# Moving the last three second-layernorm normalisations of the attention pipeline from GpSimd to the Vector engine

A Trainium2 kernel in raw Bass, reviewed for correctness before it was run.

## The reference

~~~python
import numpy as np
import jax
import jax.numpy as jnp
def _softmax(x, axis=-1):
    return jax.nn.softmax(x, axis=axis)
def _gelu(x):
    return jax.nn.gelu(x, approximate=True)
def _silu(x):
    return jax.nn.silu(x)
def _sigmoid(x):
    return jax.nn.sigmoid(x)
def _layernorm(x, axis=-1, eps=1e-05):
    m = jnp.mean(x, axis=axis, keepdims=True)
    v = jnp.var(x, axis=axis, keepdims=True)
    return (x - m) / jnp.sqrt(v + eps)
def _scatter_add(tgt, idx, src, axis=0):
    return tgt.at[idx].add(src)
def _segment_sum(src, seg, n):
    return jax.ops.segment_sum(src, seg, n)
kernel_name = 'mk_sandwich_d1_jaxref_r8_7fdab2'
def setup_inputs(seed: int=0):
    np.random.seed(seed)
    _w = jnp.asarray
    def _L0_attn_setup():
        import jax, jax.numpy as jnp
        import numpy as np
        B, T, C, R = (8, 128, 128, 64)
        EPS = 1e-05
        key = jax.random.key(seed)
        ks = jax.random.split(key, 8)
        x = jax.random.normal(ks[0], (B, T, C), dtype=jnp.float32)
        W_attn = jax.random.normal(ks[1], (3 * C, C), dtype=jnp.float32) * 0.02
        W_proj = jax.random.normal(ks[2], (C, C), dtype=jnp.float32) * 0.02
        lora_attn_A = jax.random.normal(ks[3], (C, R), dtype=jnp.float32) * 0.02
        lora_attn_B = jax.random.normal(ks[4], (R, 3 * C), dtype=jnp.float32) * 0.02
        lora_proj_A = jax.random.normal(ks[5], (C, R), dtype=jnp.float32) * 0.02
        lora_proj_B = jax.random.normal(ks[6], (R, C), dtype=jnp.float32) * 0.02
        bn_gamma = jnp.ones((3 * C,), dtype=jnp.float32)
        bn_beta = jnp.zeros((3 * C,), dtype=jnp.float32)
        return {'x': x, 'W_attn': W_attn, 'W_proj': W_proj, 'lora_attn_A': lora_attn_A, 'lora_attn_B': lora_attn_B, 'lora_proj_A': lora_proj_A, 'lora_proj_B': lora_proj_B, 'bn_gamma': bn_gamma, 'bn_beta': bn_beta}
    _L0_attn_in = _L0_attn_setup()
    def _L0_ffn_setup():
        import jax, jax.numpy as jnp
        import numpy as np
        E = 16
        F_C = 2.0
        D = 128
        I = 4 * D
        IS = 2 * D
        B, S = (4, 128)
        key = jax.random.key(seed)
        ks = jax.random.split(key, 8)
        w = 0.02
        return {'hidden_states': jax.random.normal(ks[0], (B, S, D), dtype=jnp.float32), 'gate_w': jax.random.normal(ks[1], (E, D), dtype=jnp.float32) * w, 'Wg': jax.random.normal(ks[2], (E, I, D), dtype=jnp.float32) * w, 'Wu': jax.random.normal(ks[3], (E, I, D), dtype=jnp.float32) * w, 'Wd': jax.random.normal(ks[4], (E, D, I), dtype=jnp.float32) * w, 'Sg': jax.random.normal(ks[5], (IS, D), dtype=jnp.float32) * w, 'Su': jax.random.normal(ks[6], (IS, D), dtype=jnp.float32) * w, 'Sd': jax.random.normal(ks[7], (D, IS), dtype=jnp.float32) * w}
    _L0_ffn_in = _L0_ffn_setup()
    _d = {'L0_attn_x': _L0_attn_in['x'], 'L0_attn_W_attn': _L0_attn_in['W_attn'], 'L0_attn_W_proj': _L0_attn_in['W_proj'], 'L0_attn_lora_attn_A': _L0_attn_in['lora_attn_A'], 'L0_attn_lora_attn_B': _L0_attn_in['lora_attn_B'], 'L0_attn_lora_proj_A': _L0_attn_in['lora_proj_A'], 'L0_attn_lora_proj_B': _L0_attn_in['lora_proj_B'], 'L0_attn_bn_gamma': _L0_attn_in['bn_gamma'], 'L0_attn_bn_beta': _L0_attn_in['bn_beta'], 'L0_ffn_gate_w': _L0_ffn_in['gate_w'], 'L0_ffn_Wg': _L0_ffn_in['Wg'], 'L0_ffn_Wu': _L0_ffn_in['Wu'], 'L0_ffn_Wd': _L0_ffn_in['Wd'], 'L0_ffn_Sg': _L0_ffn_in['Sg'], 'L0_ffn_Su': _L0_ffn_in['Su'], 'L0_ffn_Sd': _L0_ffn_in['Sd']}
    _x0 = _d['L0_attn_x']
    _d['L0_attn_x'] = jax.random.normal(jax.random.fold_in(jax.random.key(seed), 1), (16, 256, 128), dtype=_x0.dtype)
    del _x0
    return _d
def reference(L0_attn_x, L0_attn_W_attn, L0_attn_W_proj, L0_attn_lora_attn_A, L0_attn_lora_attn_B, L0_attn_lora_proj_A, L0_attn_lora_proj_B, L0_attn_bn_gamma, L0_attn_bn_beta, L0_ffn_gate_w, L0_ffn_Wg, L0_ffn_Wu, L0_ffn_Wd, L0_ffn_Sg, L0_ffn_Su, L0_ffn_Sd):
    def _L0_attn_ref(x, W_attn, W_proj, lora_attn_A, lora_attn_B, lora_proj_A, lora_proj_B, bn_gamma, bn_beta):
        import jax, jax.numpy as jnp
        import numpy as np
        B, T, C, R = (8, 128, 128, 64)
        EPS = 1e-05
        Bb, Tt, Cc = x.shape
        Wm_attn = W_attn + (lora_attn_A @ lora_attn_B).reshape(W_attn.shape)
        xa = jnp.einsum('btc,dc->btd', x, Wm_attn)
        mean = xa.mean(axis=(0, 1))
        var = xa.var(axis=(0, 1))
        xa = (xa - mean) * jax.lax.rsqrt(var + EPS) * bn_gamma + bn_beta
        q, k, v = jnp.split(xa, 3, axis=-1)
        scale = 1.0 / jnp.sqrt(jnp.asarray(Cc, dtype=x.dtype))
        att = jnp.einsum('btc,bsc->bts', q, k) * scale
        causal = jnp.tril(jnp.ones((Tt, Tt), dtype=bool))
        att = jnp.where(causal[None, :, :], att, -jnp.inf)
        att = jax.nn.softmax(att, axis=-1)
        y = jnp.einsum('bts,bsc->btc', att, v)
        y = jnp.einsum('btc,dc->btd', y, W_proj)
        Wm_proj = W_proj + (lora_proj_A @ lora_proj_B).reshape(W_proj.shape)
        y = jnp.einsum('btc,dc->btd', y, Wm_proj)
        return y
    def _L0_ffn_ref(hidden_states, gate_w, Wg, Wu, Wd, Sg, Su, Sd):
        import jax, jax.numpy as jnp
        import numpy as np
        E = 16
        F_C = 2.0
        D = 128
        I = 4 * D
        IS = 2 * D
        B, S = (4, 128)
        b, s, d = hidden_states.shape
        T = b * s
        C = int(T * F_C / E)
        flat_x = hidden_states.reshape(T, d)
        logits = flat_x @ gate_w.T
        scores = jax.nn.softmax(logits, axis=-1).T
        topk_weight, topk_idx = jax.lax.top_k(scores, C)
        xg = flat_x[topk_idx]
        g = jnp.einsum('ecd,eid->eci', xg, Wg)
        u = jnp.einsum('ecd,eid->eci', xg, Wu)
        h = jax.nn.gelu(g, approximate=False) * u
        eo = jnp.einsum('eci,edi->ecd', h, Wd)
        eo = eo * topk_weight[..., None]
        flat_out = jnp.zeros_like(flat_x).at[topk_idx.reshape(-1)].add(eo.reshape(-1, d))
        out = flat_out.reshape(b, s, d)
        sg = hidden_states @ Sg.T
        su = hidden_states @ Su.T
        shared = jax.nn.gelu(sg, approximate=False) * su @ Sd.T
        return out + shared
    x = L0_attn_x
    x = x + _layernorm(_L0_attn_ref(_layernorm(x, axis=-1), L0_attn_W_attn, L0_attn_W_proj, L0_attn_lora_attn_A, L0_attn_lora_attn_B, L0_attn_lora_proj_A, L0_attn_lora_proj_B, L0_attn_bn_gamma, L0_attn_bn_beta), axis=-1)
    x = x + _layernorm(_L0_ffn_ref(_layernorm(x, axis=-1), L0_ffn_gate_w, L0_ffn_Wg, L0_ffn_Wu, L0_ffn_Wd, L0_ffn_Sg, L0_ffn_Su, L0_ffn_Sd), axis=-1)
    return x
_drawn_inputs = setup_inputs
def setup_inputs(seed=0):
    import zlib
    import numpy as np
    out = dict(_drawn_inputs(seed))
    spreads = {'L0_attn_bn_gamma': (1.0, 0.2), 'L0_attn_bn_beta': (0.0, 0.1)}
    factors = {}
    for name, (base, spread) in spreads.items():
        noise = np.random.default_rng([zlib.crc32(name.encode()), seed]).standard_normal(out[name].shape)
        drawn = base * np.exp(spread * noise) if base else spread * noise
        out[name] = jnp.asarray(drawn.astype(out[name].dtype))
    for name, factor in factors.items():
        out[name] = (out[name] * factor).astype(out[name].dtype)
    return out
~~~

## The kernel before

This version passed the check below.

Parts that the change does not touch are left out, as marked.

~~~python
from contextlib import ExitStack
import concourse.bass as bass
from concourse import mybir
F32 = mybir.dt.float32
BF16 = mybir.dt.bfloat16
F16 = mybir.dt.float16
I32 = mybir.dt.int32
ALU = mybir.AluOpType
ACT = mybir.ActivationFunctionType
AX = mybir.AxisListType.X
P = 128
EPS = 1e-5
MASKED = -1.0e30
ds = bass.ds
def pipeline(eng, body, steps, lo, hi, turn=2):
    for n in range(lo):
        body(n // turn, n % turn)
    with eng.Fori(lo // turn, hi // turn) as h:
        for k in range(turn):
            body(h, k)
    for n in range(hi, steps):
        body(n // turn, n % turn)
# ... lines 23 to 30 left out
def build(nc, x, low_rank_in, attn_w_in, ffn_w_in, w_experts, out):
    TOK = x.shape[0]
    D = x.shape[1]
    NT = TOK // P
    B = TOK // 256
    R = low_rank_in.shape[0]
    E = w_experts.shape[0]
    CAP = TOK * 2 // E
    NS = CAP // P
    IC = w_experts.shape[2] // (3 * P)
    GU = 2 * IC * P
    SC = (ffn_w_in.shape[1] - E) // (3 * P)
    NG = TOK // 512
    NCH = TOK // P
    ROW = D + E
    DIGITS = 15
    FOUR_BIT = 21
    LEFT = (2 * DIGITS - 2 - FOUR_BIT) // 2 + 1
    UPPER = DIGITS - 8
    SCALE = float(D) ** -0.5
    W_UP = 64.0
    assert D == P and CAP == 512 and E * 8 == P and NCH * E == 512 and NG * 2 == DIGITS + 1
    table = nc.dram_tensor("token_table", [TOK, ROW], F32, kind="Internal").ap()
    acc = nc.dram_tensor("ffn_sum", [TOK, D], F32, kind="Internal").ap()
    with ExitStack() as ctx:
        def sb(name, shape, dt=F32):
            return ctx.enter_context(nc.sbuf_tensor(name, shape, dt))
        def sem(name):
            return ctx.enter_context(nc.semaphore(name))
        bank = [ctx.enter_context(nc.psum_tensor(f"bank{i}", [P, 512], F32)) for i in range(8)]
# ... lines 61 to 123 left out
        stat2 = sb("stat2", [P, 2, 2, 6])
        mv2 = sb("mv2", [P, 2, 2, 2])
        veps2 = sb("veps2", [P, 2, 4])
        rstd2 = sb("rstd2", [P, 2, 4])
        xr = sb("xr", [P, 2, 2, D])
        xrT = sb("xrT", [P, 2, 256])
        ffn_w = sb("ffn_w", [P, 3 * SC * P + E])
# ... lines 131 to 221 left out
        f_var = sem("f_var")
        norm_pow = sem("norm_pow")
        xr_less_mean = sem("xr_less_mean")
        xr_ready = sem("xr_ready")
        xr_stored = [sem(f"xr_stored{i}") for i in range(2)]
        xr_turned = sem("xr_turned")
        xrT_ready = sem("xrT_ready")
        xrT_kept = [sem(f"xrT_kept{i}") for i in range(2)]
# ... lines 230 to 246 left out
        sh_out_copied = sem("sh_out_copied")
        sh_stored = [sem(f"sh_stored{i}") for i in range(2)]
        rank_dve = sem("rank_dve")
        rank_pe = sem("rank_pe")
        rank_act = sem("rank_act")
        gu_loaded = [sem(f"gu_loaded{i}") for i in range(2)]
        down_loaded = [sem(f"down_loaded{i}") for i in range(2)]
        gu_hi_ready = sem("gu_hi_ready")
        gu_lo_ready = sem("gu_lo_ready")
        started_ready = sem("started_ready")
        looked_up = sem("looked_up")
        idx_step = sem("idx_step")
        gathered = [sem(f"gathered{i}") for i in range(2)]
        xg_turned = sem("xg_turned")
        xgT_hi_ready = sem("xgT_hi_ready")
        xgT_lo_ready = sem("xgT_lo_ready")
        kept = sem("kept")
        gate_done = sem("gate_done")
        up_done = sem("up_done")
        gelu_done = sem("gelu_done")
        hid_done = sem("hid_done")
        eo_done = sem("eo_done")
        tail_done = sem("tail_done")
        tail_scaled = sem("tail_scaled")
        eo_scaled = sem("eo_scaled")
        scattered = [sem(f"scattered{i}") for i in range(2)]
        sum_loaded = [sem(f"sum_loaded{i}") for i in range(4)]
        fin_step = sem("fin_step")
        fin_var = sem("fin_var")
        fin_pow = sem("fin_pow")
        fin_shift = sem("fin_shift")
        fin_normed = sem("fin_normed")
        fin_ready_pool = sem("fin_ready_pool")
        fin_ready_dve = sem("fin_ready_dve")
        stored = sem("stored")
        PER_MAX, PER_IDX = 3, 4
        SOFT = ((0, 3 * NT // 4), (3 * NT // 4, NT))
        SOFT_STEP = B + 3
        A_STEPS, A_LO, A_HI = B + 7, 8, B - 2
        E_TURN, E_LO, E_HI = 4, 4, E - 4
        x_v = x.rearrange("(t q) d -> q t d", q=P)
        out_v = out.rearrange("(t q) d -> q t d", q=P)
        acc_v = acc.rearrange("(t q) d -> q t d", q=P)
        table_v = table.rearrange("(t q) r -> q t r", q=P)
        acc_sb = xT[:, :].rearrange("p (t d) -> p t d", d=D)
        def normed(g, i, width):
            return xn[:, ds(g, 1), i, 0:width].rearrange("p a d -> p (a d)")
        block = ctx.enter_context(nc.Block())
        @block.sync
        def _(sp):
            for g in range(NG):
                if g >= 4:
                    sp.wait_ge(x_loaded[g % 4], 16 * (g // 4))
                sp.dma_start(x_sb[:, 4 * g:4 * g + 4, :], x_v[:, 4 * g:4 * g + 4, :]).then_inc(x_loaded[g % 4], 16)
            for e in range(2):
                sp.dma_start(w_gu[:, e, :], w_experts[e, :, 0:GU]).then_inc(gu_loaded[e], 16)
            for e in range(2):
                sp.dma_start(w_down[:, e, :], w_experts[e, :, GU:]).then_inc(down_loaded[e], 16)
            def load_now(n, k):
                need(sp, vals_done, n - 1)
                sp.dma_start(xT_now[:, k, :], xT[:, ds(256 * n, 256)]).then_inc(xT_now_loaded[k], 16)
            def body(h, k):
                if s := stage(h, k, -1, B):
                    load_now(s[0], s[2])
                if s := stage(h, k, 4, B):
                    n, _, kk = s
                    sp.wait_ge(xr_ready, n + 1)
                    sp.dma_start(table_v[:, ds(2 * n, 2), 0:D], xr[:, kk, :, :]).then_inc(xr_stored[kk], 16)
                if s := stage(h, k, 5, B):
                    n, _, kk = s
                    sp.wait_ge(xrT_ready, n + 1)
                    sp.dma_start(xT[:, ds(256 * n, 256)], xrT[:, kk, :]).then_inc(xrT_kept[kk], 16)
            sp.wait_ge(xT_ready, NG)
            load_now(0, 0)
            pipeline(sp, body, A_STEPS, A_LO, A_HI)
            for p in range(2):
                sp.wait_ge(soft_dve[p], 5)
            sp.dma_start(table_v[:, :, D:ROW], score[:, :, :]).then_inc(score_stored, 16)
            sp.wait_ge(score_stored, 16)
# ... lines 326 to 355 left out
            for g in range(NG):
                sp.wait_ge(fin_ready_pool, g + 1)
                sp.wait_ge(fin_ready_dve, g + 1)
                sp.dma_start(out_v[:, 4 * g:4 * g + 4, :], x_sb[:, 4 * g:4 * g + 4, :]).then_inc(stored, 16)
            sp.wait_ge(stored, 16 * NG)
        @block.gpsimd
        def _(pool):
# ... lines 363 to 377 left out
                                             fill=MASKED, base=0, pattern=[[-1, P]], channel_multiplier=1))
            step(nc.gpsimd.memset(ones16[:], 1.0))
            nc.gpsimd.memset(ones[:], 1.0).then_inc(consts_ready, 1)
            def first(h, k):
                if s := stage(h, k, 0, NG):
                    g = s[0]
                    pool.wait_ge(ln1_var, g + 1)
                    need(pool, ln1_done_act, 2 * (g - 1))
                    nc.gpsimd.tensor_tensor(rstd[:, k, :], veps[:, k, :], neg_half[:, :],
                                            ALU.pow).then_inc(ln1_rstd, 1)
            pipeline(pool, first, NG, 2, NG)
            pool.wait_ge(fold_dve, 6)
            nc.gpsimd.tensor_tensor(bn[:, 4, :], bn[:, 3, :], neg_half[:, 0:3], ALU.pow).then_inc(fold_pow, 1)
            step(nc.gpsimd.affine_select(out=before[:, :], in_=ones16[:, :], compare_op=ALU.is_gt, fill=0.0, base=0,
                                         pattern=[[1, P]], channel_multiplier=-1))
            step(nc.gpsimd.memset(shift[:], 0.0))
            step(diagonal(shift[:, :], 1.0, 1))
            step(nc.gpsimd.memset(differ[:], 0.0))
            step(diagonal(differ[:, :], 1.0, 0))
            step(diagonal(differ[:, :], -1.0, 1))
            step(nc.gpsimd.memset(same_expert[:], 0.0))
            for off in range(-(P // E) + 1, P // E):
                step(diagonal(same_expert[:, :], 1.0, E * off))
            step(nc.gpsimd.iota(digits[:], pattern=[[0, DIGITS + 1], [1, 3]], base=1, channel_multiplier=0))
            step(nc.gpsimd.iota(digit_shift[:], pattern=[[-2, DIGITS + 1], [0, 3]], base=2 * DIGITS - 2,
                                channel_multiplier=0))
            step(nc.gpsimd.iota(place_shift[:, 0, :, :], pattern=[[-2, DIGITS], [0, 3]], base=2 * DIGITS - 2 - FOUR_BIT,
                                channel_multiplier=0))
            step(nc.gpsimd.iota(place_shift[:, 1, :, :], pattern=[[2, DIGITS], [0, 3]], base=FOUR_BIT - 2 * DIGITS + 2,
                                channel_multiplier=0))
            step(nc.gpsimd.memset(four[:], 4.0))
            step(nc.gpsimd.iota(slot_row[:], pattern=[[1, CAP]], base=0, channel_multiplier=0,
                                allow_small_or_imprecise_dtypes=True))
            step(nc.gpsimd.iota(slot_col[:], pattern=[[P, NS], [0, 32]], base=0, channel_multiplier=1,
                                allow_small_or_imprecise_dtypes=True))
            step(nc.gpsimd.memset(scan_keep[:], 1.0))
            step(nc.gpsimd.memset(scan_keep[:, :, 0:1], 0.0))
            nc.gpsimd.memset(rank_steps[:, :, 32:33], 1.0).then_inc(consts_ready, 1)
            def body(h, k):
                if s := stage(h, k, 4, B):
                    n, hh, kk = s
                    pool.wait_ge(norm_var, n + 2)
                    need(pool, xr_turned, n - 1)
                    need(pool, xr_stored[kk], 16 * hh)
                    nc.gpsimd.tensor_tensor(xr[:, kk, :, :], x_sb[:, ds(2 * n, 2), :],
                                            mv2[:, 1 - kk, :, 0:1].to_broadcast([P, 2, D]),
                                            ALU.subtract).then_inc(xr_less_mean, 1)
                    pool.wait_ge(xr_less_mean, n + 1)
                    pool.wait_ge(norm_pow, n + 2)
                    nc.gpsimd.tensor_tensor(xr[:, kk, :, :], xr[:, kk, :, :],
                                            rstd2[:, 1 - kk, 2:4].unsqueeze(2).to_broadcast([P, 2, D]),
                                            ALU.mult).then_inc(xr_ready, 1)
                if s := stage(h, k, 2, B + 2):
                    n, _, kk = s
                    if not isinstance(n, int) or n < B:
                        pool.wait_ge(f_squared, 2 * n + 2)
                    need(pool, norm_pow, n - 1)
                    pool.sem_inc(pool_waited, 1)
                    nc.gpsimd.tensor_scalar(veps2[:, kk, 0:2], square_sum[:, kk, :], 1.0 / D, EPS, ALU.mult,
                                            ALU.add).then_inc(f_var, 1)
                    pool.wait_ge(f_var, n + 1)
                    pool.wait_ge(norm_var, n + 1)
                    need(pool, xr_ready, n - 2)
                    nc.gpsimd.tensor_tensor(rstd2[:, kk, :], veps2[:, kk, :], neg_half[:, :],
                                            ALU.pow).then_inc(norm_pow, 1)
            pipeline(pool, body, A_STEPS, A_LO, A_HI)
            with pool.Fori(0, NG // 2) as h:
                for k in range(2):
                    g = 2 * h + k
                    for c in range(SC):
                        pool.wait_ge(sh_gelu, SC * g + c + 1)
                        pool.wait_ge(sh_up, SC * g + c + 1)
                        nc.gpsimd.tensor_tensor(shid[:, k, c, :], sgelu[:, c, :], sup[:, c, :],
                                                ALU.mult).then_inc(sh_hid, 1)
            def gather(s):
                n, _, k4 = s
                k = k4 % 2
                pool.wait_ge(score_stored, 16)
                pool.wait_ge(idx_step, PER_IDX * (n + 1))
# ... lines 457 to 463 left out
            def scatter(s):
                n, h, k4 = s
                k, pair = k4 % 2, 2 * h + k4 // 2
                for g in range(2):
                    pool.wait_ge(sh_stored[g], 16 * (NG // 2))
                tail = isinstance(n, int) and n == E - 1
                if not tail:
                    pool.wait_ge(eo_scaled, 2 * (n + 1))
                if k == 0:
                    need(pool, scattered[1], 16 * NS * pair)
                else:
                    pool.wait_ge(scattered[0], 16 * NS * (pair + 1))
                pool.sem_inc(pool_waited, 1)
# ... lines 477 to 487 left out
            for b in range(2):
                pool.wait_ge(xr_stored[b], 16 * (B // 2))
            gather((0, 0, 0))
            gather((1, 0, 1))
            pipeline(pool, experts, E + 1, E_LO, E_HI, E_TURN)
            def last(h, k):
# ... lines 494 to 499 left out
                if s := stage(h, k, 1, NG):
                    g = s[0]
                    pool.wait_ge(fin_normed, 4 * g + 2)
                    t = ds(4 * g, 2)
                    nc.gpsimd.tensor_tensor(x_sb[:, t, :], x_sb[:, t, :], acc_sb[:, t, :],
                                            ALU.add).then_inc(fin_ready_pool, 1)
            pipeline(pool, last, NG + 1, 2, NG)
        @block.tensor
        def _(pe):
            pe.wait_ge(consts_ready, 1)
            def prepare(part):
# ... lines 511 to 516 left out
                elif part == 1:
# ... lines 518 to 522 left out
                    nc.tensor.transpose(bank[6][:, 0:P], wmp[:, :], ident[:, :]).then_inc(prep_pe, 1)
                else:
                    pe.wait_ge(prep_act, 4)
                    for j in range(3):
# ... lines 527 to 531 left out
            for g in range(NG):
                pe.wait_ge(ln1_done, 2 * g + 2)
                pe.wait_ge(ln1_done_act, 2 * g + 2)
                if g >= 2:
                    pe.wait_ge(xT_ready, g - 1)
                for part in (("turn", "moments") if g < NG - 1 else ("moments", "turn")):
                    for j in range(4):
                        if part == "turn":
                            last = nc.tensor.transpose(bank[g % 2][:, j * P:(j + 1) * P], xn[:, g, j, 0:D],
                                                       ident[:, :])
                        else:
                            last = nc.tensor.matmul(bank[2][:, 0:D + 1], xn[:, g, j, 0:D], xn[:, g, j, :],
                                                    start=g == 0 and j == 0, stop=g == NG - 1 and j == 3)
                    if part == "turn":
                        last.then_inc(ln1_turned, 1)
# ... lines 547 to 570 left out
            def body(h, k):
# ... lines 572 to 601 left out
                if s := stage(h, k, 5, B):
                    n, _, kk = s
                    pe.wait_ge(xr_ready, n + 1)
                    need(pe, xrT_ready, n)
                    for j in range(2):
                        last = nc.tensor.transpose(bank[6][:, j * P:(j + 1) * P], xr[:, kk, j, :], ident[:, :])
                    last.then_inc(xr_turned, 1)
                if s0:
                    n, hh, kk = s0
                    if isinstance(n, int) and n == 0:
                        pe.wait_ge(fold_dve, 17)
                    pe.wait_ge(xT_now_loaded[kk], 16 * (hh + 1))
                    need(pe, vals_copied, n)
                    for j in range(2):
# ... lines 616 to 769 left out
        def _(act):
# ... lines 771 to 806 left out
            def body(h, k):
# ... lines 808 to 827 left out
                if s := stage(h, k, 5, B):
                    n, hh, kk = s
                    act.wait_ge(xr_turned, n + 1)
                    need(act, logits_done, n - 1)
                    need(act, xrT_kept[kk], 16 * hh)
                    nc.scalar.activation(xrT[:, kk, :], bank[6][:, 0:256], ACT.Copy).then_inc(xrT_ready, 1)
                if s := stage(h, k, 2, B):
# ... lines 835 to 837 left out
                    for j in range(2):
                        need(act, f_squared, 2 * n + j)
                        nc.scalar.activation(squares[:, :], f[:, kk, j, :], ACT.Square,
                                             accum_out=square_sum[:, kk, j:j + 1]).then_inc(f_squared, 1)
                if isinstance(h, int) and 2 * h + k == SOFT_STEP:
                    soft_exponents(0)
            def soft_exponents(p):
# ... lines 845 to 858 left out
            def shared(h, k):
# ... lines 860 to 867 left out
                if s := stage(h, k, 1, NG):
                    g, hh, kk = s
                    act.wait_ge(sh_out_done, g + 1)
                    need(act, sh_stored[kk], 16 * hh)
                    nc.scalar.activation(sout[:, kk, :, :], bank[5][:, :].rearrange("p (j d) -> p j d", d=D),
                                         ACT.Copy).then_inc(sh_out_copied, 1)
# ... lines 874 to 917 left out
        def _(dve):
# ... lines 919 to 921 left out
            def stats(h, j, k):
                g = 4 * h + j
                dve.wait_ge(x_loaded[j], 16 * (h + 1))
                for i in range(4):
                    nc.vector.bn_stats(stat[:, k, i, :],
                                       x_sb[:, ds(4 * g + i, 1), :].rearrange("p a d -> p (a d)")).then_inc(ln1_step, 1)
                dve.wait_ge(ln1_step, 2 + LN1 * g + 4)
                dve.sem_inc(dve_waited, 1)
                for i in range(4):
                    nc.vector.bn_aggr(mv[:, k, i, :], stat[:, k, i, :]).then_inc(ln1_step, 1)
                before_this = not isinstance(g, int) or g >= 1
                if before_this:
                    shift_and_norm(g - 1, 1 - k, 0)
# ... lines 935 to 938 left out
            def shift_and_norm(g, k, i):
                if i == 0:
                    dve.wait_ge(ln1_rstd, g + 1)
                    need(dve, ln1_done_act, 2 * (g - 1))
                    nc.vector.scalar_tensor_tensor(out=shiftm[:, k, :], in0=mv[:, k, :, 0], scalar=-1.0,
                                                   in1=rstd[:, k, :], op0=ALU.mult, op1=ALU.mult).then_inc(ln1_shift, 1)
                nc.vector.tensor_scalar(normed(g, i, D), x_sb[:, ds(4 * g + i, 1), :].rearrange("p a d -> p (a d)"),
                                        mv[:, k, i, 0:1], rstd[:, k, i:i + 1], ALU.subtract,
                                        ALU.mult).then_inc(ln1_done, 1)
            for g in range(4):
                stats(0, g, g % 2)
# ... lines 950 to 955 left out
            nc.vector.scalar_tensor_tensor(out=p2T[:, :], in0=p2T_mean[:, :].to_broadcast([P, D]), scalar=-1.0 / D,
                                           in1=p2T_raw[:, :], op0=ALU.mult, op1=ALU.add).then_inc(fold_mean, 1)
            for i in range(2):
                shift_and_norm(NG - 1, (NG - 1) % 2, i)
            dve.wait_ge(moments_done, 1)
            nc.vector.tensor_scalar(gram[:, :], bank[2][:, 0:D + 1], 1.0 / TOK, None, ALU.mult).then_inc(fold_dve, 1)
            dve.wait_ge(fold_pe, 1)
            dve.wait_ge(prep_act, 6)
            nc.vector.tensor_tensor(wgram[:, :], bank[3][:, 0:384], wmT[:, :], ALU.mult).then_inc(fold_dve, 1)
            dve.wait_ge(fold_pe, 2)
            nc.vector.tensor_copy(bn[:, 0, :], bank[4][:, 0:3]).then_inc(fold_dve, 1)
            dve.wait_ge(fold_dve, 3)
            nc.vector.tensor_tensor(bn[:, 1, :], bn[:, 0, :], bn[:, 0, :], ALU.mult).then_inc(fold_dve, 1)
            dve.wait_ge(fold_pe, 3)
            dve.wait_ge(fold_dve, 4)
            nc.vector.tensor_tensor(bn[:, 2, :], bank[5][:, 0:3], bn[:, 1, :], ALU.subtract).then_inc(fold_dve, 1)
            dve.wait_ge(fold_dve, 5)
            nc.vector.tensor_scalar(bn[:, 3, :], bn[:, 2, :], 0.0, EPS, ALU.max, ALU.add).then_inc(fold_dve, 1)
            dve.wait_ge(fold_pow, 1)
            nc.vector.tensor_tensor(bn[:, 5, :], bn[:, 4, :], gamma[:, :], ALU.mult).then_inc(fold_dve, 1)
            dve.wait_ge(fold_dve, 7)
            for j in range(2):
                nc.vector.tensor_scalar(wns[:, j, :], wn[:, j, :], bn[:, 5, j:j + 1], None, ALU.mult).then_inc(fold_dve, 1)
            nc.vector.tensor_tensor(bn[:, 6, :], bn[:, 0, :], bn[:, 5, :], ALU.mult).then_inc(fold_dve, 1)
            nc.vector.tensor_scalar(wns[:, 2, :], wn[:, 2, :], bn[:, 5, 2:3], None, ALU.mult).then_inc(fold_dve, 1)
            dve.wait_ge(fold_dve, 10)
            nc.vector.tensor_tensor(bn[:, 7, :], beta[:, :], bn[:, 6, :], ALU.subtract).then_inc(fold_dve, 1)
            dve.wait_ge(fold_dve, 12)
            nc.vector.tensor_copy(bv_wide[:, :], bn[:, 7, 2:3].to_broadcast([P, P])).then_inc(fold_dve, 1)
# ... lines 985 to 991 left out
            dve.wait_ge(fold_dve, 17)
            def body(h, k):
                if s := stage(h, k, 1, B):
                    n, _, kk = s
                    dve.wait_ge(exp_done, 2 * n + 2)
                    need(dve, f_ready, 2 * (n - 1))
                    nc.vector.reciprocal(rsums[:, kk, :], psums[:, kk, :]).then_inc(rsums_done, 1)
                if s := stage(h, k, 0, B):
                    n, _, kk = s
                    dve.wait_ge(scores_done, n + 1)
                    for j, (lo, hi) in enumerate(((0, P), (P, 384))):
                        nc.vector.tensor_reduce(top[:, kk, j:j + 1], bank[1 + kk][:, lo:hi], AX,
                                                ALU.max).then_inc(max_step, 1)
                    dve.wait_ge(max_step, PER_MAX * n + 2)
                    nc.vector.tensor_scalar(nbias[:, kk, :], top[:, kk, :], -SCALE, None, ALU.mult).then_inc(max_step, 1)
                if s := stage(h, k, 2, B):
                    n, _, kk = s
                    dve.wait_ge(f_done, n + 1)
                    dve.wait_ge(rsums_done, n + 1)
                    for j in range(2):
                        nc.vector.scalar_tensor_tensor(
                            out=f[:, kk, j, :], in0=bank[5][:, j * D:(j + 1) * D], scalar=rsums[:, kk, j:j + 1],
                            in1=outw[:, 1, :], op0=ALU.mult, op1=ALU.add).then_inc(f_ready, 1)
                if s := stage(h, k, 3, B):
                    n, _, kk = s
                    dve.wait_ge(norm_pow, n + 1)
                    for j in range(2):
                        xt = x_sb[:, ds(2 * n + j, 1), :].rearrange("p a d -> p (a d)")
                        nc.vector.scalar_tensor_tensor(out=xt, in0=f[:, kk, j, :], scalar=rstd2[:, kk, j:j + 1],
                                                       in1=xt, op0=ALU.mult, op1=ALU.add).then_inc(x2_ready, 1)
                    for j in range(2):
                        dve.wait_ge(x2_ready, 2 * n + 1 + j)
                        dve.sem_inc(dve_waited, 1)
                        nc.vector.bn_stats(stat2[:, 1 - kk, j, :],
                                           x_sb[:, ds(2 * n + j, 1), :].rearrange("p a d -> p (a d)")).then_inc(x2_stats, 1)
                if s := stage(h, k, 2, B + 2):
                    n, _, kk = s
                    if not isinstance(n, int) or 0 < n <= B:
                        dve.wait_ge(x2_stats, 2 * n)
                    need(dve, xr_less_mean, n - 2)
                    dve.sem_inc(dve_waited, 1)
                    for j in range(2):
                        nc.vector.bn_aggr(mv2[:, kk, j, :], stat2[:, kk, j, :]).then_inc(norm_aggr, 1)
                    dve.wait_ge(norm_aggr, 2 * n + 2)
                    need(dve, norm_pow, n - 1)
                    nc.vector.tensor_scalar(veps2[:, kk, 2:4], mv2[:, kk, :, 1], EPS, None, ALU.add).then_inc(norm_var, 1)
                if isinstance(h, int) and 2 * h + k == SOFT_STEP:
                    soft_less_max(0)
                if isinstance(h, int) and 2 * h + k == SOFT_STEP + 1:
                    soft_divide(0)
            def soft_less_max(p):
                lo, hi = SOFT[p]
                dve.wait_ge(logits_done, hi // 2)
                lg = bank[(7, 0)[p]][:, 0:(hi - lo) * E].rearrange("p (t e) -> p t e", e=E)
                nc.vector.tensor_reduce(rmax[:, lo:hi], lg, AX, ALU.max).then_inc(soft_dve[p], 1)
                dve.wait_ge(soft_dve[p], 1)
                nc.vector.tensor_tensor(logit[:, lo:hi, :], lg, rmax[:, lo:hi].unsqueeze(2).to_broadcast([P, hi - lo, E]),
                                        ALU.subtract).then_inc(soft_dve[p], 1)
            def soft_divide(p):
                lo, hi = SOFT[p]
                dve.wait_ge(soft_exp[p], 1)
                nc.vector.tensor_reduce(rsum[:, lo:hi], logit[:, lo:hi, :], AX, ALU.add).then_inc(soft_dve[p], 1)
                dve.wait_ge(soft_dve[p], 3)
                nc.vector.reciprocal(rinv[:, lo:hi], rsum[:, lo:hi]).then_inc(soft_dve[p], 1)
                dve.wait_ge(soft_dve[p], 4)
                nc.vector.tensor_tensor(score[:, lo:hi, :], logit[:, lo:hi, :],
                                        rinv[:, lo:hi].unsqueeze(2).to_broadcast([P, hi - lo, E]),
                                        ALU.mult).then_inc(soft_dve[p], 1)
            pipeline(dve, body, A_STEPS, A_LO, A_HI)
            soft_less_max(1)
            soft_divide(1)
            dve.wait_ge(consts_ready, 2)
            nc.vector.tensor_scalar(digit_clamped[:, :, :], digit_shift[:, :, :], 0.0, None, ALU.max).then_inc(search_step, 1)
            dve.wait_ge(search_step, 1)
            nc.vector.tensor_tensor(digit_bits[:, :, :], digits[:, :, :], digit_clamped[:, :, :],
                                    ALU.logical_shift_left).then_inc(search_step, 1)
            dve.wait_ge(search_step, 2)
            nc.vector.memset(digit_bits[:, DIGITS:, :], 0).then_inc(search_step, 1)
            nc.vector.tensor_copy(cand[:, 0, :], digit_bits[:, 0, :]).then_inc(search_step, 1)
            nc.vector.memset(count[:, 3:7], float(CAP)).then_inc(search_step, 1)
            for side, digits_there, op in ((0, slice(0, LEFT), ALU.logical_shift_left),
                                           (1, slice(LEFT, DIGITS), ALU.logical_shift_right)):
                nc.vector.tensor_tensor(four_bits[:, digits_there, :], four[:, digits_there, :].bitcast(I32),
                                        place_shift[:, side, digits_there, :], op).then_inc(search_step, 1)
            dve.wait_ge(search_step, 3)
            nc.vector.tensor_tensor(digit_flip[:, :, :], digit_bits[:, 0:DIGITS, :], digit_bits[:, 1:, :],
# ... lines 1078 to 1085 left out
            FIRST, PER = 9, 3
# ... lines 1087 to 1103 left out
            for i in range(UPPER):
                search(i, i % 2, 0 if i < LEFT else 1, upper)
            search(UPPER, UPPER % 2, 1)
            with dve.Fori((UPPER + 1) // 2, DIGITS // 2) as h:
# ... lines 1108 to 1111 left out
            def ranks():
# ... lines 1113 to 1124 left out
                for i, (src, dst) in enumerate(((above, above_sum), (equal, equal_sum))):
                    dve.wait_ge(rank_dve, 3 + i)
                    nc.vector.tensor_tensor_scan(flat(dst), flat(scan_keep), flat(src), 0.0,
                                                 ALU.mult, ALU.add).then_inc(rank_dve, 1)
                dve.wait_ge(rank_pe, 2)
                nc.vector.tensor_scalar(wanted[:, :], bank[7][:, 2 * E:3 * E], -1.0, float(CAP), ALU.mult,
                                        ALU.add).then_inc(rank_dve, 1)
                dve.wait_ge(rank_dve, 7)
                nc.vector.tensor_tensor(equal_before[:, :], bank[7][:, E:2 * E], wanted[:, :], ALU.min).then_inc(rank_dve, 1)
                dve.wait_ge(rank_dve, 8)
                nc.vector.tensor_tensor(wanted_here[:, :], wanted[:, :], equal_before[:, :],
                                        ALU.subtract).then_inc(rank_dve, 1)
                nc.vector.tensor_tensor(chunk_base[:, :], bank[7][:, 0:E], equal_before[:, :], ALU.add).then_inc(rank_dve, 1)
                dve.wait_ge(rank_dve, 9)
                nc.vector.tensor_tensor(equal_taken[:, :, :], equal_sum[:, :, :],
                                        wanted_here[:, :].unsqueeze(2).to_broadcast([P, E, 32]),
                                        ALU.min).then_inc(rank_dve, 1)
                dve.wait_ge(rank_pe, 4)
                nc.vector.tensor_copy(first_rank[:, :], bank[6][:, 0:E]).then_inc(rank_dve, 1)
# ... lines 1144 to 1150 left out
            def index(s):
# ... lines 1152 to 1158 left out
                nc.vector.scalar_tensor_tensor(out=idx_f[:, :], in0=lk[:, :, 32], scalar=32.0, in1=passed_sum[:, :],
                                               op0=ALU.mult, op1=ALU.add).then_inc(idx_step, 1)
                dve.wait_ge(idx_step, PER_IDX * n + 3)
                nc.vector.tensor_scalar(idx_in[:, k4, :], idx_f[:, :], -32.0, None, ALU.add).then_inc(idx_step, 1)
            def keep_scores(s):
# ... lines 1164 to 1166 left out
                nc.vector.tensor_scalar(weight[:, k4, :].unsqueeze(2), xg[:, k4 % 2, :, ds(D + n, 1)], 1.0 / W_UP, None,
                                        ALU.mult).then_inc(kept, 1)
            def weights_lo(s):
                n, _, k4 = s
# ... lines 1171 to 1173 left out
                nc.vector.scalar_tensor_tensor(out=w_gu_lo[:, k, :], in0=w_gu[:, k, :], scalar=W_UP,
                                               in1=w_gu_hi[:, k, :], op0=ALU.mult,
                                               op1=ALU.subtract).then_inc(gu_lo_ready, 1)
            def tokens_lo(s):
                n, _, k4 = s
# ... lines 1179 to 1181 left out
                nc.vector.tensor_tensor(xgT_lo[:, k, :], bank[1][:, :], xgT_hi[:, k, :],
                                        ALU.subtract).then_inc(xgT_lo_ready, 1)
            def scale_out(s):
                n, h, k4 = s
                k = k4 % 2
                if isinstance(n, int) and n == E - 1:
                    dve.wait_ge(scattered[k], 16 * NS * (E // 2 - 1))
                    nc.vector.tensor_copy(idx_out[:, k4, :], idx_in[:, k4, :]).then_inc(tail_scaled, 1)
                    for t in range(NS):
                        dve.wait_ge(tail_done, t + 1)
                        dve.wait_ge(kept, E)
                        nc.vector.tensor_scalar(eo[:, k, t, :], bank[2 + t][:, 0:D],
                                                weight[:, k4, t:t + 1], None, ALU.mult).then_inc(tail_scaled, 1)
                    return
                dve.wait_ge(eo_done, n + 1)
# ... lines 1197 to 1199 left out
                nc.vector.tensor_tensor(eo[:, k, :, :], bank[6 + k][:, :].rearrange("p (t d) -> p t d", d=D),
                                        weight[:, k4, :].unsqueeze(2).to_broadcast([P, NS, D]),
                                        ALU.mult).then_inc(eo_scaled, 1)
            def experts(h, k):
                this, following = stage(h, k, 0, E, E_TURN), stage(h, k, -1, E, E_TURN)
                later = stage(h, k, -3, E, E_TURN)
                def hidden(c):
                    if this:
# ... lines 1208 to 1212 left out
                        nc.vector.tensor_tensor(hid[:, kk % 2, c, :], gelu[:, c % 2, :], bank[4 + c % 2][:, :],
                                                ALU.mult).then_inc(hid_done, 1)
                hidden(0)
                if later:
# ... lines 1217 to 1256 left out
            def last_shift(g, k):
                dve.wait_ge(fin_pow, g + 1)
                need(dve, fin_normed, 4 * (g - 1))
                nc.vector.scalar_tensor_tensor(out=shiftm[:, k, :], in0=mv[:, k, :, 0], scalar=-1.0, in1=rstd[:, k, :],
                                               op0=ALU.mult, op1=ALU.mult).then_inc(fin_shift, 1)
            def last_add(g):
                dve.wait_ge(fin_normed, 4 * g + 4)
                t = ds(4 * g + 2, 2)
                nc.vector.tensor_tensor(x_sb[:, t, :], x_sb[:, t, :], acc_sb[:, t, :], ALU.add).then_inc(fin_ready_dve, 1)
            for g in range(4):
                last_norm(0, g)
# ... lines 1268 to 1273 left out
def kernel(**inputs):
# ... lines 1275 to 1294 left out
    args = {k: nc.dram_tensor(f"in_{k}", v.shape, mybir.dt.from_np(v.dtype), kind="ExternalInput").ap()
            for k, v in arrays.items()}
    out = nc.dram_tensor("out", (x.shape[0] * x.shape[1], d), F32, kind="ExternalOutput").ap()
# ... lines 1298 to 1301 left out
~~~

## The change

The attention pipeline ends with a few unrolled steps in which GpSimd still has two elementwise passes per block for the FFN input `xr`, while the Vector engine has little left to do. The change gives blocks `XR_DVE = B - 3` and later to the Vector engine, which does the subtract and the multiply in one `tensor_scalar` with per-partition mean and rstd. GpSimd skips those blocks. The Vector engine takes over the waits on the transposes and stores, and its wait on `xr_less_mean` is capped at the count GpSimd now reaches.

~~~diff
--- before.py
+++ after.py
@@ -282,8 +282,9 @@
         PER_MAX, PER_IDX = 3, 4
         SOFT = ((0, 3 * NT // 4), (3 * NT // 4, NT))
         SOFT_STEP = B + 3
         A_STEPS, A_LO, A_HI = B + 7, 8, B - 2
+        XR_DVE = B - 3
         E_TURN, E_LO, E_HI = 4, 4, E - 4
         x_v = x.rearrange("(t q) d -> q t d", q=P)
         out_v = out.rearrange("(t q) d -> q t d", q=P)
         acc_v = acc.rearrange("(t q) d -> q t d", q=P)
@@ -413,9 +414,9 @@
             step(nc.gpsimd.memset(scan_keep[:], 1.0))
             step(nc.gpsimd.memset(scan_keep[:, :, 0:1], 0.0))
             nc.gpsimd.memset(rank_steps[:, :, 32:33], 1.0).then_inc(consts_ready, 1)
             def body(h, k):
-                if s := stage(h, k, 4, B):
+                if (s := stage(h, k, 4, B)) and not (isinstance(s[0], int) and s[0] >= XR_DVE):
                     n, hh, kk = s
                     pool.wait_ge(norm_var, n + 2)
                     need(pool, xr_turned, n - 1)
                     need(pool, xr_stored[kk], 16 * hh)
@@ -1027,15 +1028,24 @@
                 if s := stage(h, k, 2, B + 2):
                     n, _, kk = s
                     if not isinstance(n, int) or 0 < n <= B:
                         dve.wait_ge(x2_stats, 2 * n)
-                    need(dve, xr_less_mean, n - 2)
+                    need(dve, xr_less_mean, min(n - 2, XR_DVE) if isinstance(n, int) else n - 2)
                     dve.sem_inc(dve_waited, 1)
                     for j in range(2):
                         nc.vector.bn_aggr(mv2[:, kk, j, :], stat2[:, kk, j, :]).then_inc(norm_aggr, 1)
                     dve.wait_ge(norm_aggr, 2 * n + 2)
                     need(dve, norm_pow, n - 1)
                     nc.vector.tensor_scalar(veps2[:, kk, 2:4], mv2[:, kk, :, 1], EPS, None, ALU.add).then_inc(norm_var, 1)
+                if (s := stage(h, k, 4, B)) and isinstance(s[0], int) and s[0] >= XR_DVE:
+                    n, hh, kk = s
+                    dve.wait_ge(norm_pow, n + 2)
+                    dve.wait_ge(xr_turned, n - 1)
+                    dve.wait_ge(xr_stored[kk], 16 * hh)
+                    for j in range(2):
+                        last = nc.vector.tensor_scalar(xr[:, kk, j, :], x_sb[:, 2 * n + j, :], mv2[:, 1 - kk, j, 0:1],
+                                                       rstd2[:, 1 - kk, 2 + j:3 + j], ALU.subtract, ALU.mult)
+                    last.then_inc(xr_ready, 1)
                 if isinstance(h, int) and 2 * h + k == SOFT_STEP:
                     soft_less_max(0)
                 if isinstance(h, int) and 2 * h + k == SOFT_STEP + 1:
                     soft_divide(0)
~~~

## The check

The check is the build for the chip, then a run in the instruction-level simulator with its race detector on. The run must end, and the outputs must be finite and agree with the reference within bounds. The ways it can end:

A. it passes
B. a data race: two accesses to the same memory (SBUF, PSUM or DRAM) that nothing orders, a PSUM bank conflict among them
C. a semaphore race: a wait that different increments can meet, or an increment or clear that is not ordered with a wait and can change what the wait sees
D. deadlock or hang: instructions wait on each other for ever, whether the build finds the cycle, the simulator stops, or the run times out
E. NaN or inf turns up in an output or on the way
F. wrong values: finite, but they differ from the reference by more than the check allows
G. a read of memory that was never written or still holds another tile's data, or an access out of bounds
H. the build refuses the kernel: no space, an operand or instruction that the hardware rules do not allow, or a check of the builder such as low-precision accumulation
I. the chip stops the program with an error

## The review, before the run

With the given inputs B = 16, so there are 23 steps: 0–7 unrolled, 8–13 in the `Fori`, 14–22 unrolled. `XR_DVE` is 13. Stage 4 of blocks 13, 14 and 15 falls on steps 17, 18 and 19, all unrolled, so the `isinstance` tests split the work cleanly. Loop trips cover only n = 4..9 and stay on GpSimd.

**Counts.**
- `xr_less_mean` now ends at 13. The cap `min(n - 2, XR_DVE)` gives 13 for n = 15, 16 and 17, so there is no hang.
- `xr_ready` gets 13 increments from GpSimd and 3 from DVE, still 16.

**Two engines on `xr_ready`.** DVE's first increment (n = 13) follows `dve.wait_ge(norm_pow, 15)`. GpSimd issues that pow (stage 2, n = 14, step 16) after the multiply for block 12. With in-order completion, increment 14 cannot overtake 13, so SP's and PE's `n + 1` waits keep their meaning.

**Reuse of `xr`.** For n = 13, kk = 1 and hh = 6. `xr_turned >= 12` and `xr_stored[1] >= 96` cover block 11. Blocks 14 and 15 need 112 on their own store semaphore, which is seven stores. Safe.

**Inputs of the new `tensor_scalar`.** `x_sb` was waited through `x2_ready`, `mv2` through `norm_aggr`, and `rstd2` through `norm_pow`. Only the second of the two instructions increments. That is enough if DVE completes in order, the idiom PE already uses.

**`rstd2` overwritten by GpSimd.** The pow for n = 16 waits `xr_ready >= 14` and for n = 17 waits 15. Both are DVE's own increments, so this is safe.

**Deadlock.**
- DVE step 17 needs PE step 16 and SP step 15.
- GpSimd step 18 needs DVE step 17.
- DVE step 19 needs GpSimd step 18.
- No cycle appears. `norm_var` is issued before the new block in each step.

**Shapes and numerics.** The operands are [P, D] with two fp32 [P, 1] scalars. It is the same (x − mean)·rstd.

**`mv2` overwritten by DVE (least trusted).** Block n reads `mv2[:, 1 - kk]`, and `bn_aggr` of stage-2 index n + 3 overwrites that half. Before the change, `need(dve, xr_less_mean, n - 2)` protected the read. The capped wait no longer covers blocks 13 and 14.

- Index 16 (step 18) overwrites half 0, read by block 13 at step 17. In between, DVE waits on `x2_ready` and `x2_stats`, incremented by its own later instructions. In-order completion makes that enough.
- Index 17 (step 19) overwrites half 1, read by block 14 at the end of step 18. At step 19 stages 0, 1, 2 (B) and 3 are all empty. The `x2_stats` wait is skipped because `0 < n <= B` is false for 17.
- Only `xr_less_mean >= 13` remains, which says nothing about block 14. `sem_inc(dve_waited, 1)` is not a wait. So `nc.vector.bn_aggr(mv2[:, 1, j, :], ...)` follows two `tensor_scalar` instructions that read `mv2[:, 1, j, 0:1]`, and no wait on their completion stands between.

On ACT, DVE and GpSimd the rest of the kernel does not rely on program order for such an overwrite. ACT waits `need(act, f_squared, 2 * n + j)` before rewriting its scratch `squares`. DVE waits on its own `f_ready` before rewriting `rsums`. GpSimd waits on its own `norm_pow` before rewriting `veps2`. The Trainium skill's VectorE page likewise says the drain between Vector operations is no data-visibility fence.

On an in-order engine this write-after-read would probably do no harm, and index 17's result is never used. A detector that wants a semaphore between overlapping instructions of one engine would still report it. A wait on `xr_ready >= n - 2` for n = 16 and 17 would close the gap. If same-engine write-after-read is exempt, the version passes.

A 0.40, B 0.47, C 0.06, D 0.02, E 0.01, F 0.01, G 0.01, H 0.01, I 0.01

Forecast: B

## The result

The version failed with a data race.

~~~text
RaceCondition: Single-core race (core 0)
WRITE(mv2) without proper synchronization with prior op READ(mv2) which is DVE instruction #331, but this WRITE is only synchronized with DVE instructions through #329.
Prior Instruction I-4501 : DVE TensorScalarPtr wait:S[xr_stored0]>=112 out=[dt.float32@xr_set:[[512, 128], [1, 128]]] in=[dt.float32@x_sb_set+3584:[[4096, 128], [1, 128]], dt.float32@mv2_set+4:[[8, 128], [1, 1]], dt.float32@rstd2_set+6:[[8, 128], [1, 1]]] op0=AluOpType.subtract reverse0=False op1=AluOpType.mult reverse1=False apply_transpose=False is_tensor_scalar_addr=False is_scalar_tensor_tensor=False is_tensor_tensor_scan=False negate_second_output=False 
Current Instruction I-4505 : DVE BNStatsAggregate out=[dt.float32@mv2_set+4:[[8, 128], [1, 2]]] in=[dt.float32@stat2_set+12:[[24, 128], [1, 6]]]  update:S[norm_aggr]++1
~~~

## The repair

A later version passed the same check. Against the failing version:

~~~diff
--- before.py
+++ after.py
@@ -1023,19 +1023,22 @@
                     for j in range(2):
                         dve.wait_ge(x2_ready, 2 * n + 1 + j)
                         dve.sem_inc(dve_waited, 1)
                         nc.vector.bn_stats(stat2[:, 1 - kk, j, :],
                                            x_sb[:, ds(2 * n + j, 1), :].rearrange("p a d -> p (a d)")).then_inc(x2_stats, 1)
                 if s := stage(h, k, 2, B + 2):
                     n, _, kk = s
                     if not isinstance(n, int) or 0 < n <= B:
                         dve.wait_ge(x2_stats, 2 * n)
-                    need(dve, xr_less_mean, min(n - 2, XR_DVE) if isinstance(n, int) else n - 2)
+                    if isinstance(n, int) and n - 2 > XR_DVE:
+                        dve.wait_ge(xr_ready, n - 2)
+                    else:
+                        need(dve, xr_less_mean, n - 2)
                     dve.sem_inc(dve_waited, 1)
                     for j in range(2):
                         nc.vector.bn_aggr(mv2[:, kk, j, :], stat2[:, kk, j, :]).then_inc(norm_aggr, 1)
                     dve.wait_ge(norm_aggr, 2 * n + 2)
                     need(dve, norm_pow, n - 1)
                     nc.vector.tensor_scalar(veps2[:, kk, 2:4], mv2[:, kk, :, 1], EPS, None, ALU.add).then_inc(norm_var, 1)
                 if (s := stage(h, k, 4, B)) and isinstance(s[0], int) and s[0] >= XR_DVE:
                     n, hh, kk = s
                     dve.wait_ge(norm_pow, n + 2)
~~~

## Why

The fault is a write-after-read on `mv2` inside the Vector engine's own stream. Block n reads its mean with `mv2[:, 1 - kk, j, 0:1]` in the new `tensor_scalar`. The stage-2 index n + 3 rewrites the same half with `nc.vector.bn_aggr(mv2[:, kk, j, :], stat2[:, kk, j, :])`.

In the old kernel GpSimd did the read, and `need(dve, xr_less_mean, n - 2)` held the rewrite back until it was done. The change moved the reads of blocks 13, 14 and 15 to DVE, where they increment only `xr_ready`. It also capped the wait: `min(n - 2, XR_DVE)`. With B = 16, `XR_DVE` is 13, so for n = 16 and 17 the wait asks for 13 and says nothing about blocks 13 and 14. The cap prevents a hang, but the wait no longer orders the new reads before the rewrite.

The operands place the message exactly:
- `xr_stored0` >= 112 is 16 * 7, so hh = 7 and kk = 0, which is block 14.
- `x_sb_set+3584` is 28 rows of 128, so tile 28 = 2 * 14 + 0, which is j = 0.
- `mv2_set+4` is half 1 of `[P, 2, 2, 2]`, and `rstd2_set+6` is half 1, column 2.
- The writer reads `stat2_set+12`, half 1, j = 0. The only stage-2 index of that half that comes after block 14's read is 17, at step 19.

The order on DVE is as follows. At step 18 block 14's two `tensor_scalar` instructions come last. At step 19 stages 0, 1, 2 (below B) and 3 are empty, and the `x2_stats` wait is skipped because `0 < n <= B` is false for 17. Only `xr_less_mean >= 13` remains, then `sem_inc(dve_waited, 1)`, which waits for nothing, and then the write. The checker therefore knows DVE's instructions only through #329, while the read is #331.

Index 16 has the same weakened wait but is not the reported one. Between block 13's read at step 17 and that rewrite at step 18, DVE waits on `x2_ready` and `x2_stats`. Its later instructions increment both, and that covers the earlier read.

In the repair the lines that remove the fault are `if isinstance(n, int) and n - 2 > XR_DVE:` and `dve.wait_ge(xr_ready, n - 2)`. For n = 17 this waits for 15. GpSimd supplies 13 increments and DVE's blocks 13 and 14 supply the 14th and 15th, so 15 means that block 14's second `tensor_scalar` has completed and, on DVE's in-order stream, the first too. The wait is on instructions already issued, so it cannot hang. It is a true ordering of reader before writer.

For n = 16 the wait of 14 is direct but, on the reasoning above, redundant. The `else` branch restores the original wait. For n = 15 it asks for 13, as the cap did.

The GpSimd skip, the new `tensor_scalar` block and its waits on `norm_pow`, `xr_turned` and `xr_stored` are unchanged by the repair. The block's read is one side of the race, but the missing order lay in the wait before the rewrite. A repair for n = 17 alone was not run.

## On a chip

Probably no harm: in the printed lines `stat2` half 1 was last written with block 14's statistics, index 15 had already aggregated them into `mv2` half 1, and index 17 writes the same mean and variance again, so even an early write would leave the value as it was. This rests on the code, and no chip run is shown. The Trainium skill's VectorE page measures stale reads after writes without a semaphore, not this write after a read.

## The review in hindsight

The review forecast B and named the failing pair: index 17's `bn_aggr` against block 14's two `tensor_scalar` reads of `mv2[:, 1, j, 0:1]`. The deciding step was to put n = 16 and n = 17 through the capped wait separately. It saw that index 16 is covered by `x2_ready` and `x2_stats`, and that at step 19 every such wait is absent: "Only `xr_less_mean >= 13` remains, which says nothing about block 14." Its suggested wait on `xr_ready >= n - 2` is the repair that passed.

Two points were loose. The skill's warning about the drain concerns a read after a write, and the review leaned on it for a write after a read. The better support was the kernel's own habit, which it also cited: DVE waits on its own `f_ready` before rewriting `rsums`. It also stopped at "index 17's result is never used" and did not notice that the rewrite stores the values already there, which the indices of `stat2` show.

## What to carry to other kernels

When work moves from one engine to another, list every wait that protected the buffers it reads, and check that the rewrite of each buffer is still ordered after the new reader's completion, as the repair does with a wait on the existing `xr_ready`. Capping a wait so that it cannot hang removes the ordering that this wait gave for the trips above the cap. Check the last drain trips one by one: other stages may be empty there, and the waits that ordered the buffer by accident disappear with them. The race detector here asked for a completion wait between a read and a later overlapping write even on one engine.
